# A change to a kernel

A Trainium2 kernel in raw Bass. Each change is traced through the code before it is run; then its result is given, and at the end why.

## The inputs

From the reference program:

~~~python
kernel_name = 'mk_sandwich_d2_jaxref_r8_a190e8'
~~~

The reference program's inputs, by name, type and shape:

~~~text
L0_attn_x: float32 [4, 1024, 128]
L0_attn_norm_w: float32 [128]
L0_attn_norm_b: float32 [128]
L0_attn_qkv_w: float32 [384, 128]
L0_attn_qkv_b: float32 [384]
L0_attn_proj_w: float32 [128, 128]
L0_attn_proj_b: float32 [128]
L0_ffn_w_up: float32 [512, 128]
L0_ffn_w_down: float32 [128, 512]
L1_attn_Wq: float32 [128, 128]
L1_attn_bq: float32 [128]
L1_attn_Wk: float32 [128, 128]
L1_attn_bk: float32 [128]
L1_attn_Wv: float32 [128, 128]
L1_attn_bv: float32 [128]
L1_attn_Wo: float32 [128, 128]
L1_attn_bo: float32 [128]
L1_ffn_Wg: float32 [128, 24]
L1_ffn_W1: float32 [24, 128, 512]
L1_ffn_b1: float32 [24, 512]
L1_ffn_W2: float32 [24, 512, 128]
L1_ffn_b2: float32 [24, 128]
L1_ffn_ln_hid_w: float32 [4, 512]
L1_ffn_ln_hid_b: float32 [4, 512]
L1_ffn_ln_out_w: float32 [128]
L1_ffn_ln_out_b: float32 [128]
~~~

## The kernel

This version passes the check below. Parts that the changes do not touch are left out, as marked.

~~~python
from contextlib import ExitStack
import numpy as np
import concourse.bass as bass
from concourse import mybir
F32 = mybir.dt.float32
BF16 = mybir.dt.bfloat16
I32 = mybir.dt.int32
ALU = mybir.AluOpType
ACT = mybir.ActivationFunctionType
AX = mybir.AxisListType
P = 128
B, L, D = 4, 1024, 128
T = B * L // P
TB = L // P
FF = 512
# ... lines 16 to 18 left out
EPS = 1e-5
LN_EPS = 1e-6
HEADS, HD = 16, 8
NQ = HEADS // 4
class Chain:
    def __init__(self, engine, sem):
        self.engine, self.sem, self.n = engine, sem, 0
# ... lines 26 to 38 left out
def finish_stats(nc, chain, st, mean, vn, t1, t2, n=D):
# ... lines 40 to 56 left out
def first_attention(nc, R, A):
    with ExitStack() as ctx:
        sb = lambda n, s, d=F32: ctx.enter_context(nc.sbuf_tensor(n, s, d))
        pb = lambda n: ctx.enter_context(nc.psum_tensor(n, [P, 512], F32))
        used = []
        sem = lambda n: used.append(ctx.enter_context(nc.semaphore(n))) or used[-1]
        X, ident, ones = R["X"], R["ident"], R["ones"]
        Y = sb("a_y", [P, T, D])
        Z = sb("a_z", [P, T, D + 4])
# ... lines 66 to 73 left out
        mean, v128, r1, r2, t1, t2 = (sb(f"a_s{i}", [P, T]) for i in range(6))
# ... lines 75 to 82 left out
        nmr = sb("a_nmr", [P, T])
# ... lines 84 to 91 left out
        w_in = sem("w_in")
        ident_done, ones_done = sem("ident_done"), sem("ones_done")
        var_done, std_done, z_done = sem("var_done"), sem("std_done"), sem("z_done")
# ... lines 95 to 101 left out
        r_ready, ln_done, nmr_done, y_done = sem("r_ready"), sem("ln_done"), sem("nmr_done"), sem("y_done")
        vs, ps = sem("a_vec"), sem("a_pool")
# ... lines 104 to 110 left out
        def _(act):
            for dst, src in ((wq, "wq_t"), (wk, "wk_t"), (wv, "wv"), (wvt, "wv_t"), (pj, "proj_t"),
                             (nw, "norm_w"), (nb, "norm_b"), (bvc, "bv")):
                act.dma_start(dst[:], A[src]).then_inc(w_in, 16)
            act.dma_start(rows[:], A["rows"]).then_inc(w_in, 16)
            act.dma_start(up[:], A["w_up"]).then_inc(w_in, 16)
            act.dma_start(dn[:], A["w_down"]).then_inc(w_in, 16)
            for b in range(B):
# ... lines 119 to 121 left out
                nc.scalar.activation(r2[:, tb], v128[:, tb], ACT.Sqrt, bias=R["c_eps2"],
                                     scale=(1.0 + EPS) / D).then_inc(std_done, 1)
            for k in range(2 * B):
                act.wait_ge(zt_mm, k + 1)
                nc.scalar.copy(ZT[:, k * CH:(k + 1) * CH], pT[k % 2][:]).then_inc(zt_done, 1)
            for b in range(B):
                act.wait_ge(nm_done, b + 1)
                nc.scalar.activation(W[:, b, :], pW[b][:, 0:P], ACT.Exp, bias=nm[:, b:b + 1],
                                     scale=1.0 / 32.0, accum_out=den[:, b:b + 1]).then_inc(exp_done, 1)
            def std(b):
                tb = slice(b * TB, (b + 1) * TB)
                act.wait_ge(var_done, B + b + 1)
                nc.scalar.activation(r1[:, tb], v128[:, tb], ACT.Sqrt, bias=R["c_eps"],
                                     scale=1.0 / D).then_inc(std_done, 1)
            def normed(b):
                act.wait_ge(nmr_done, b + 1)
                for t in range(b * TB, (b + 1) * TB):
                    y = nc.scalar.activation(Y[:, t, :], Y[:, t, :], ACT.Identity, bias=nmr[:, t:t + 1],
                                             scale=r1[:, t:t + 1])
                y.then_inc(y_done, 1)
# ... lines 142 to 148 left out
        def _(pool):
# ... lines 150 to 152 left out
            nc.gpsimd.memset(ones[:], 1.0).then_inc(ones_done, 1)
            nc.gpsimd.memset(Z[:, :, D:D + 1], 1.0).then_inc(ones_done, 1)
# ... lines 155 to 164 left out
            for b in range(B - 1):
                tb = slice(b * TB, (b + 1) * TB)
                pool.wait_ge(y_done, b + 1)
                nc.gpsimd.tensor_tensor(X[:, tb, :], X[:, tb, :], Y[:, tb, :], ALU.add).then_inc(ps, 1)
            pool.wait_ge(ps, B)
        @block.vector
        def _(v):
            c = Chain(v, vs)
            def fold_weights():
                v.wait_ge(w_in, 11 * 16)
# ... lines 175 to 189 left out
            def ternary():
                for w, out, k in ((up, R["up_t"], 0), (dn, R["down_t"], 1)):
                    c.run(nc.vector.tensor_scalar(pk[:], w[:], thr[:, 2 + k:3 + k], None, ALU.is_lt))
                    c.run(nc.vector.scalar_tensor_tensor(out[:], w[:], thr[:, k:k + 1], pk[:],
                                                         ALU.is_gt, ALU.subtract))
            def stats(b, src):
                tb = slice(b * TB, (b + 1) * TB)
                stats_of(nc, c, src[:, tb, :], st[:, tb, :], TB)
                finish_stats(nc, c, st[:, tb, :], mean[:, tb], v128[:, tb], t1[:, tb],
                             t2[:, tb]).then_inc(var_done, 1)
            def normed(b):
                tb = slice(b * TB, (b + 1) * TB)
                v.wait_ge(std_done, b + 1)
                c.mark(nc.vector.reciprocal(r2[:, tb], r2[:, tb]))
                nc.vector.reciprocal(r1[:, tb], r1[:, tb]).then_inc(r_ready, 1)
                c.wait()
                for t in range(b * TB, (b + 1) * TB):
                    z = nc.vector.tensor_scalar(Z[:, t, 0:D], X[:, t, :], mean[:, t:t + 1], r2[:, t:t + 1],
                                                ALU.subtract, ALU.mult)
                    if t % TB == TB - 1:
                        z.then_inc(z_done, 1)
            def score_max(b):
                v.wait_ge(s_mm, b + 1)
                c.run(nc.vector.tensor_reduce(nm[:, b:b + 1], pW[b][:, 0:P], AX.X, ALU.max, negate=True))
# ... lines 214 to 218 left out
            def n_copy(b):
# ... lines 220 to 223 left out
                nc.vector.tensor_tensor(Y[:, tb, :], Y[:, tb, :],
                                        pM[:, 2 * P:3 * P].unsqueeze(1).broadcast_to([P, TB, P]),
# ... lines 226 to 232 left out
            def scales(b):
                tb = slice(b * TB, (b + 1) * TB)
                v.wait_ge(std_done, B + b + 1)
                c.run(nc.vector.reciprocal(r1[:, tb], r1[:, tb]))
                nc.vector.scalar_tensor_tensor(nmr[:, tb], mean[:, tb], -1.0, r1[:, tb], ALU.mult,
                                               ALU.mult).then_inc(nmr_done, 1)
            v.wait_ge(ones_done, 5)
            v.wait_ge(x_in[0], 16)
            stats(0, X)
            for b in range(B):
                if b + 1 < B:
                    v.wait_ge(x_in[b + 1], 16)
                    stats(b + 1, X)
                normed(b)
# ... lines 247 to 255 left out
            nc.vector.scalar_tensor_tensor(rr[:], rows2[:, 1:2, :].broadcast_to([1, B, P]), float(L),
# ... lines 257 to 284 left out
            v.wait_ge(nmr_done, B)
            for t in range(T - TB, T):
                c.mark(nc.vector.tensor_scalar(Y[:, t, :], Y[:, t, :], r1[:, t:t + 1], nmr[:, t:t + 1],
                                               ALU.mult, ALU.add))
            c.wait()
            c.run(nc.vector.tensor_tensor(X[:, T - TB:, :], X[:, T - TB:, :], Y[:, T - TB:, :], ALU.add))
        @block.tensor
        def _(pe):
            mm = nc.tensor.matmul
# ... lines 294 to 296 left out
            mm(pM[0:1, 0:P], nb[:], wq[:], start=True, stop=True)
            mm(pM[0:1, P:2 * P], nb[:], wk[:], start=True, stop=True)
            mm(pM[:, 2 * P:2 * P + 1], wvt[:], nb[:], start=True, stop=True).then_inc(bias_mm, 1)
            for b in range(B):
                pe.wait_ge(z_done, b + 1)
                for k in range(2):
                    if 2 * b + k >= 2:
                        pe.wait_ge(zt_done, 2 * b + k - 1)
                    for j in range(4):
                        tr = nc.tensor.transpose(pT[k][:, j * P:(j + 1) * P], Z[:, b * TB + 4 * k + j, 0:D], ident[:])
                    tr.then_inc(zt_mm, 1)
                if b == 0:
                    pe.wait_ge(folded, 2)
                    pe.wait_ge(abs_done, 1)
                    mm(pM[:, 0:2], ones[:], ab[:], start=True, stop=True).then_inc(abs_mm, 1)
                for t in range(b * TB, (b + 1) * TB):
                    g = mm(pW[b][:, 0:D + 1], Z[:, t, 0:D], Z[:, t, 0:D + 1], start=t % TB == 0, stop=t % TB == TB - 1)
                g.then_inc(g_mm, 1)
            for b in range(B):
# ... lines 316 to 318 left out
                mm(pR[0:1, b * P:(b + 1) * P], Gs[:, b, D:D + 1], ident[:], start=True, stop=True)
                s_wk = mm(pT[1][0:1, b * P:(b + 1) * P], Gs[:, b, D:D + 1], wks[:], start=True, stop=True)
            s_wk.then_inc(r_mm, 1)
            pe.wait_ge(r_done, 2)
            def t1(b):
                if b >= 2:
                    pe.wait_ge(t1_done, b - 1)
                mm(pU[b % 2][:, 0:P], Gs[:, b, 0:D], wks[:], start=True, stop=False)
                mm(pU[b % 2][:, 0:P], gr[:, b, :], rows2[:, 1, :], start=False, stop=True).then_inc(t1_mm, 1)
            def score(b):
                pe.wait_ge(t1_done, b + 1)
                mm(pW[b][:, 0:P], wqs[:], T1[:, b, :], start=True, stop=False)
                mm(pW[b][:, 0:P], rows2[:, 0, :], rr[:, b, :], start=False, stop=True).then_inc(s_mm, 1)
            def m(b):
# ... lines 333 to 337 left out
                mm(pM[:, 0:P], W[:, b, :], pj[:], start=True, stop=True).then_inc(m_mm, 1)
            def n(b):
                pe.wait_ge(m_done, b + 1)
                mm(pM[:, P:2 * P], wv[:], Ms[:, b, :], start=True, stop=True)
                mm(pM[:, 2 * P:3 * P], bvb[:], Ms[:, b, :], start=True, stop=False)
                mm(pM[:, 2 * P:3 * P], ones[0:1, :], rows[:, 2, :], start=False, stop=True).then_inc(n_mm, 1)
            def output(b, k):
                if b >= 1:
                    pe.wait_ge(o_read, 2 * b + k - 1)
                for j in range(4):
                    t = b * TB + 4 * k + j
                    last = mm(pO[k][:, j * P:(j + 1) * P], ZT[:, t * P:(t + 1) * P], N1[:, b, :], start=True, stop=True)
                last.then_inc(o_mm, 1)
            t1(0)
            for b in range(B):
                if b + 1 < B:
                    t1(b + 1)
# ... lines 355 to 367 left out
def feed_forward(nc, R, A):
    with ExitStack() as ctx:
        sb = lambda n, s, d=F32: ctx.enter_context(nc.sbuf_tensor(n, s, d))
        pb = lambda n: ctx.enter_context(nc.psum_tensor(n, [P, 512], F32))
        used = []
        sem = lambda n: used.append(ctx.enter_context(nc.semaphore(n))) or used[-1]
        X, ident, ones = R["X"], R["ident"], R["ones"]
        Z = sb("f_z", [P, T, D])
# ... lines 376 to 378 left out
        O = sb("f_o", [P, T, D])
        st = sb("f_st", [P, T, 6])
        mean, v128, r1, r2, t1, t2, ssq, mean2, q1, q2, nmr = (sb(f"f_s{i}", [P, T]) for i in range(11))
        PARTS = (slice(0, 3 * TB), slice(3 * TB, T))
# ... lines 383 to 386 left out
        var_done, std_done, z_done, zt_mm, zt_done = (sem(n) for n in (
            "var_done", "std_done", "z_done", "zt_mm", "zt_done"))
# ... lines 389 to 393 left out
        vs, ps = sem("f_vec"), sem("f_pool")
        block = ctx.enter_context(nc.Block())
        @block.scalar
        def _(act):
            def std(b):
                tb = slice(b * TB, (b + 1) * TB)
                act.wait_ge(var_done, b + 1)
                nc.scalar.activation(r1[:, tb], v128[:, tb], ACT.Sqrt, bias=R["c_eps"], scale=1.0 / D)
                nc.scalar.activation(r2[:, tb], v128[:, tb], ACT.Sqrt, scale=1.0 / D).then_inc(std_done, 1)
            def zt(k):
                act.wait_ge(zt_mm, k + 1)
                nc.scalar.copy(ZT[:, k * CH:(k + 1) * CH], pT[k % 2][:]).then_inc(zt_done, 1)
            def deviations(part, ts):
                act.wait_ge(s_done, 2 * part + 1)
                nc.scalar.activation(q1[:, ts], ssq[:, ts], ACT.Sqrt, scale=1.0 / FF).then_inc(rms_done, 1)
                act.wait_ge(s_done, 2 * part + 2)
                nc.scalar.activation(q2[:, ts], v128[:, ts], ACT.Sqrt, bias=R["c_eps"], scale=1.0 / D).then_inc(rms_done, 1)
# ... lines 411 to 426 left out
            for t in range(2 * TB):
                u = nc.scalar.activation(Z[:, t, :], O[:, t, :], ACT.Identity, bias=nmr[:, t:t + 1],
                                         scale=q1[:, t:t + 1])
# ... lines 430 to 433 left out
        def _(pool):
# ... lines 435 to 443 left out
            nc.gpsimd.tensor_tensor(X[:, 2 * TB:3 * TB, :], X[:, 2 * TB:3 * TB, :], Z[:, 2 * TB:3 * TB, :], ALU.add
                                    ).then_inc(ps, 1)
            for b in range(2):
                tb = slice(b * TB, (b + 1) * TB)
                pool.wait_ge(u_done, b + 1)
                nc.gpsimd.tensor_tensor(X[:, tb, :], X[:, tb, :], Z[:, tb, :], ALU.add).then_inc(ps, 1)
            pool.wait_ge(ps, NCH + 3)
        @block.vector
        def _(v):
            c = Chain(v, vs)
            def stats(b):
                tb = slice(b * TB, (b + 1) * TB)
                stats_of(nc, c, X[:, tb, :], st[:, tb, :], TB)
                finish_stats(nc, c, st[:, tb, :], mean[:, tb], v128[:, tb], t1[:, tb],
                             t2[:, tb]).then_inc(var_done, 1)
            def normed(b):
                tb = slice(b * TB, (b + 1) * TB)
                v.wait_ge(std_done, b + 1)
                c.run(nc.vector.reciprocal(r1[:, tb], r1[:, tb]))
                c.run(nc.vector.tensor_tensor(r2[:, tb], r2[:, tb], r1[:, tb], ALU.mult))
                c.run(nc.vector.tensor_scalar(r2[:, tb], r2[:, tb], 1e-8, None, ALU.add))
                c.run(nc.vector.reciprocal(r2[:, tb], r2[:, tb]))
                c.run(nc.vector.tensor_tensor(r1[:, tb], r2[:, tb], r1[:, tb], ALU.mult))
                for t in range(b * TB, (b + 1) * TB):
                    z = nc.vector.tensor_scalar(Z[:, t, :], X[:, t, :], mean[:, t:t + 1], r1[:, t:t + 1],
                                                ALU.subtract, ALU.mult)
                    if t % TB == TB - 1:
                        z.then_inc(z_done, 1)
# ... lines 472 to 487 left out
            def scales(part, ts):
                c.wait()
                v.wait_ge(q_read, (NCH - 2, NCH)[part])
                finish_stats(nc, c, st[:, ts], mean2[:, ts], v128[:, ts], t1[:, ts], t2[:, ts]).then_inc(s_done, 1)
# ... lines 492 to 494 left out
                c.run(nc.vector.tensor_tensor(t1[:, ts], q1[:, ts], q1[:, ts], ALU.mult))
                v.wait_ge(s_done, 2 * part + 1)
                nc.vector.tensor_tensor(v128[:, ts], v128[:, ts], t1[:, ts], ALU.mult).then_inc(s_done, 1)
# ... lines 498 to 500 left out
                nc.vector.scalar_tensor_tensor(nmr[:, ts], mean2[:, ts], -1.0, q1[:, ts], ALU.mult,
                                               ALU.mult).then_inc(scale_done, 1)
            def output_normed(b):
                for t in range(b * TB, (b + 1) * TB):
                    u = nc.vector.tensor_scalar(Z[:, t, :], O[:, t, :], mean2[:, t:t + 1], q1[:, t:t + 1],
                                                ALU.subtract, ALU.mult)
                return u
            stats(0)
            normed(0)
            for b in range(1, B):
                stats(b)
            for k in range(NCH):
                if k % 2 == 0 and k // 2 + 1 < B:
                    normed(k // 2 + 1)
# ... lines 515 to 525 left out
            c.run(nc.vector.tensor_tensor(X[:, T - TB:, :], X[:, T - TB:, :], Z[:, T - TB:, :], ALU.add))
        @block.tensor
        def _(pe):
            mm = nc.tensor.matmul
            def transposes(k):
                pe.wait_ge(z_done, k // 2 + 1)
                if k >= 2:
                    pe.wait_ge(zt_done, k - 1)
                for j in range(4):
                    tr = nc.tensor.transpose(pT[k % 2][:, j * P:(j + 1) * P], Z[:, 4 * k + j, :], ident[:])
                tr.then_inc(zt_mm, 1)
            def up(k):
                pe.wait_ge(zt_done, k + 1)
                for f in range(FC):
# ... lines 540 to 542 left out
                    mm(pU[f % 2][:], R["up_t"][:, f * P:(f + 1) * P], ZT[:, k * CH:(k + 1) * CH],
                       start=True, stop=True).then_inc(up_mm, 1)
            def down(k):
# ... lines 546 to 548 left out
                for j in range(4):
                    for f in range(FC):
                        last = mm(pD[k % 2][:, j * P:(j + 1) * P], H[:, k % 2, f, j * P:(j + 1) * P],
                                  R["down_t"][:, f * P:(f + 1) * P], start=f == 0, stop=f == FC - 1)
                last.then_inc(down_mm, 1)
            def sums(k):
# ... lines 555 to 557 left out
                for j in range(4):
                    last = mm(pQ[k % 2][:, j:j + 1], SQ[:, k % 3, 0, j * P:(j + 1) * P], ones[:, 0:1],
# ... lines 560 to 582 left out
UNITS = B * NQ
def second_projections(nc, R, A, S):
    with ExitStack() as ctx:
        sb = lambda n, s, d=F32: ctx.enter_context(nc.sbuf_tensor(n, s, d))
        pb = lambda n: ctx.enter_context(nc.psum_tensor(n, [P, 512], F32))
        used = []
        sem = lambda n: used.append(ctx.enter_context(nc.semaphore(n))) or used[-1]
        X, ident = R["X"], R["ident"]
        Z = sb("b_z", [P, T, D])
# ... lines 592 to 594 left out
        bab = sb("b_bab", [P, 4])
        bv = sb("b_bv", [P, P])
        cs = sb("b_cs", [P, 2, L])
        blk = sb("b_blk", [P, HEADS], BF16)
        ta, tb_, q, r = (sb(f"b_{n}", [P, 2, CH]) for n in ("ta", "tb", "q", "r"))
        sq = sb("b_sq", [P, 2, CH], BF16)
        parts = sb("b_parts", [P, 4, 3, L], BF16)
        N2 = sb("b_n2", [HEADS, 2, B * L])
        m2 = sb("b_m2", [HEADS, L])
        sh = sb("b_sh", [HEADS, B, L], BF16)
        kmax, mmax = sb("b_kmax", [HEADS, B]), sb("b_mmax", [HEADS, B])
# ... lines 606 to 612 stand in the diff
        pN, pV = pb("b_pn"), pb("b_pv")
        (w_in, var_done, std_done, z_done, zt_mm, zt_done, ab_mm, ab_read, q_done, hi_done, r_done, mid_done,
         lo_done, sq_done, n_mm, n_read, v_mm, v_read, m2_done, sh_done, m_done, pad_done, pad_out, pad_in, sh_out,
         ok_done, ok_mm) = (sem("b_" + n) for n in (
             "w_in", "var_done", "std_done", "z_done", "zt_mm", "zt_done", "ab_mm", "ab_read", "q_done", "hi_done",
# ... lines 618 to 624 stand in the diff
        @block.sync
        def _(sp):
            for dst, src in ((wab, "w_ab"), (wv, "wv1_t"), (bab, "b_ab"), (cs, "cos_sin"), (blk, "head_sum")):
                sp.dma_start(dst[:], A[src]).then_inc(w_in, 16)
            sp.dma_start(bv[:], A["bv1"].partition_broadcast(P)).then_inc(w_in, 16)
            sp.wait_ge(pad_in, 16)
            for b in range(B):
                for a in range(2):
                    r0 = 64 * a + ROW_SHIFT
                    for w in range(2):
                        sp.dma_start(S["qk"[w]][b, r0:r0 + 16].rearrange("r n h t -> r n (h t)"),
                                     pad[16 * w:16 * w + 16, :].unsqueeze(1).broadcast_to([16, NQ, 2 * L])
                                     ).then_inc(pad_out, 16)
            def stack(i, t0, nt):
# ... lines 639 to 641 left out
                for run, (g, count) in enumerate(RUNS):
                    for half in range(2):
                        rows = slice(64 * half, 64 * half + 64)
                        dst = S["qk"[w]][b, 64 * half + 8 * g:64 * half + 8 * (g + count), :, :, t0:t0 + nt]
                        if w == 0:
                            src = parts[rows, slot(i), run:run + 1, t0:t0 + nt].broadcast_to([64, count, nt])
# ... lines 648 to 667 left out
            shift_row(B - 1)
            sp.wait_ge(sh_out, B * 2 * 16)
            for i in range(4):
                sp.wait_ge(part_out[i], (B // 2 + i // 3) * 6 * 16)
        @block.scalar
        def _(act):
            def std(b):
                tb = slice(b * TB, (b + 1) * TB)
                act.wait_ge(var_done, b + 1)
                nc.scalar.activation(r1[:, tb], v128[:, tb], ACT.Sqrt, bias=R["c_eps"],
                                     scale=1.0 / D).then_inc(std_done, 1)
# ... lines 679 to 684 stand in the diff
            def norms(i):
                k, w = i // 2, i % 2
                act.wait_ge(n_mm, i + 1)
                nc.scalar.copy(N2[:, w, k * CH:(k + 1) * CH], pN[32 * w:32 * w + HEADS, :]).then_inc(n_read, 1)
            def mid(i):
# ... lines 690 to 695 stand in the diff
                    std(k // 2 + 1)
                if k + 1 < NCH:
# ... lines 698 to 703 stand in the diff
                    nc.scalar.copy(part(i, 0), q[:, i % 2, :]).then_inc(hi_done, 1)
                    if i >= 1:
                        mid(i - 1)
                    if i >= 2:
                        act.wait_ge(n_mm, i - 1)
                    nc.scalar.square(sq[:, i % 2, :], q[:, i % 2, :]).then_inc(sq_done, 1)
                    if i >= 2:
                        norms(i - 2)
                    if i % 4 == 2 and i >= 6:
                        shift(i // 4 - 1)
            mid(2 * NCH - 1)
            norms(2 * NCH - 2)
            norms(2 * NCH - 1)
            shift(B - 1)
        @block.gpsimd
        def _(pool):
            clear_semaphores(pool, R)
            nc.gpsimd.memset(pad[:], 0.0).then_inc(pad_done, 1)
            pool.wait_ge(pad_done, 1)
            pool.dma_start(pad[16:19, :], A["ones_row"]).then_inc(pad_in, 16)
            def last_part(i):
                pool.wait_ge(mid_done, i + 1)
                nc.gpsimd.tensor_tensor(part(i, 2), r[:, i % 2, :], part(i, 1),
                                        ALU.subtract).then_inc(lo_done, 1)
# ... lines 728 to 736 left out
            last_part(2 * NCH - 1)
        @block.vector
        def _(v):
            c = Chain(v, vs)
            def stats(b):
                tb = slice(b * TB, (b + 1) * TB)
                stats_of(nc, c, X[:, tb, :], st[:, tb, :], TB)
                finish_stats(nc, c, st[:, tb, :], mean[:, tb], v128[:, tb], t1[:, tb],
                             t2[:, tb]).then_inc(var_done, 1)
            def normed(b):
# ... lines 747 to 757 stand in the diff
                if i >= 2:
                    v.wait_ge(q_done, i - 1)
                v.wait_ge(ab_mm, i + 1)
                nc.vector.scalar_tensor_tensor(ta[:, i % 2, :], pA[i % 2][:], bab[:, 2 * w:2 * w + 1],
# ... lines 762 to 774 stand in the diff
                    v.wait_ge(mid_done, i - 1)
                    v.wait_ge(lo_done, i - 1)
                nc.vector.tensor_tensor(r[:, i % 2, :], q[:, i % 2, :], part(i, 0),
                                        ALU.subtract).then_inc(r_done, 1)
            def bounds(b):
                tb = slice(b * L, (b + 1) * L)
                v.wait_ge(n_read, 4 * b + 4)
                c.run(nc.vector.tensor_reduce(kmax[:, b:b + 1], N2[:, 1, tb], AX.X, ALU.max))
                if b >= 1:
                    v.wait_ge(sh_done, b)
                nc.vector.tensor_scalar(m2[:], N2[:, 0, tb], kmax[:, b:b + 1], None, ALU.mult).then_inc(m2_done, 1)
            def shifts(b):
                v.wait_ge(m_done, b + 1)
                c.mark(nc.vector.tensor_reduce(mmax[:, b:b + 1], m2[:], AX.X, ALU.max))
                nc.vector.tensor_scalar(sh[:, b, :], m2[:], -1.0, None, ALU.mult).then_inc(sh_done, 1)
            stats(0)
# ... lines 791 to 805 stand in the diff
                if i % 4 == 2 and i >= 6:
                    bounds(i // 4 - 1)
                if i % 4 == 3 and i >= 7:
                    shifts(i // 4 - 1)
            bounds(B - 1)
            shifts(B - 1)
            c.wait()
            c.run(nc.vector.tensor_reduce(ok[:, 0:1], mmax[:], AX.X, ALU.max))
            nc.vector.tensor_scalar(ok[:, 1:2], ok[:, 0:1], MAX_SHIFT / SCALE, None, ALU.is_le).then_inc(ok_done, 1)
            v.wait_ge(ok_mm, 1)
            c.run(nc.vector.tensor_scalar(R["flag"], pN[0:1, 0:1], HEADS - 0.5, None, ALU.is_lt))
        @block.tensor
        def _(pe):
            mm = nc.tensor.matmul
            def transposes(k):
                pe.wait_ge(z_done, k // 2 + 1)
                if k >= 2:
                    pe.wait_ge(zt_done, k - 1)
                for j in range(4):
                    tr = nc.tensor.transpose(pT[k % 2][:, j * P:(j + 1) * P], Z[:, 4 * k + j, :], ident[:])
                tr.then_inc(zt_mm, 1)
            def norms(i):
# ... lines 828 to 831 left out
                mm(pN[q0:q0 + HEADS, :], blk[:], sq[:, i % 2, :], start=True, stop=True).then_inc(n_mm, 1)
            transposes(0)
            pe.wait_ge(w_in, 6 * 16)
            for k in range(NCH):
                pe.wait_ge(zt_done, k + 1)
                for w in range(2):
                    i = 2 * k + w
                    if i >= 2:
                        pe.wait_ge(ab_read, 2 * i - 2)
                    zt = ZT[:, k * CH:(k + 1) * CH]
                    mm(pA[i % 2][:], wab[:, 2 * w, :], zt, start=True, stop=True)
                    mm(pB[i % 2][:], wab[:, 2 * w + 1, :], zt, start=True, stop=True).then_inc(ab_mm, 1)
                    if w == 0:
# ... lines 845 to 852 stand in the diff
                    if i >= 2:
                        norms(i - 2)
            norms(2 * NCH - 2)
            norms(2 * NCH - 1)
            pe.wait_ge(n_read, 2 * NCH)
            pe.wait_ge(ok_done, 1)
            mm(pN[0:1, 0:1], ok[:, 1:2], R["ones"][0:HEADS, 0:1], start=True, stop=True).then_inc(ok_mm, 1)
        R["used"] = used
def exact_maxima(nc, R, S):
    with ExitStack() as ctx:
        sb = lambda n, s, d=F32: ctx.enter_context(nc.sbuf_tensor(n, s, d))
        sem = lambda n: ctx.enter_context(nc.semaphore(n))
# ... lines 865 to 870 left out
        qk_in, s_mm, max_done, t_mm, parts_done, shift_out, vs = (sem("m_" + n) for n in (
# ... lines 872 to 878 left out
        def _(sp):
            slow = sp.value_load(R["flag"], min_val=0, max_val=1)
            with sp.If(slow > 0):
                for u in range(UNITS):
                    b, n = u // NQ, u % NQ
# ... lines 884 to 891 left out
        def _(v):
            slow = v.value_load(R["flag"], min_val=0, max_val=1)
            with v.If(slow > 0):
                with v.Fori(0, UNITS) as n:
                    for i in range(NS):
                        v.wait_ge(s_mm, n * NS + (i + 1))
                        nc.vector.tensor_reduce(mt[:, i // 4, i % 4:i % 4 + 1], pS[i % 2][:], AX.X,
                                                ALU.max, negate=True).then_inc(max_done, 1)
                    v.wait_ge(t_mm, n + 1)
                    nc.vector.tensor_copy(neg[:], pT[0:4, :]).then_inc(vs, 1)
                    v.wait_ge(vs, n * 5 + 1)
                    nc.vector.tensor_copy(parts[:, 0, :], neg[:]).then_inc(vs, 1)
                    v.wait_ge(vs, n * 5 + 2)
                    nc.vector.tensor_tensor(rest[:], neg[:], parts[:, 0, :], ALU.subtract).then_inc(vs, 1)
                    v.wait_ge(vs, n * 5 + 3)
                    nc.vector.tensor_copy(parts[:, 1, :], rest[:]).then_inc(vs, 1)
                    v.wait_ge(vs, n * 5 + 4)
                    nc.vector.tensor_tensor(rest[:], rest[:], parts[:, 1, :], ALU.subtract).then_inc(vs, 1)
                    v.wait_ge(vs, n * 5 + 5)
# ... lines 911 to 934 left out
HU = NQ
G = HU * TB
# ... lines 937 to 940 left out
GT = T // GR
# ... lines 942 to 945 left out
NB = NE // EB
TPB = 3
NT = NB * TPB
# ... lines 949 to 965 left out
def gather(nc, R, k, dst, rows, idx, op=ALU.bypass):
# ... lines 967 to 1014 left out
class Choice:
    def __init__(self, nc, v, c, R, W, pair):
        self.nc, self.v, self.c, self.R, self.W, self.pair = nc, v, c, R, W, pair
# ... lines 1018 to 1020 left out
    def prefixes(self):
        nc, c, W = self.nc, self.c, self.W
        for k in range(2):
            c.mark(nc.vector.tensor_tensor(W.M[:, :, k, :], self.R["iota"].unsqueeze(1).broadcast_to([P, 2 * GT, NE]),
                                           self.eidx[:, :, k:k + 1].broadcast_to([P, 2 * GT, NE]), ALU.is_equal))
# ... lines 1026 to 1038 left out
    def gates(self):
        nc, c, W = self.nc, self.c, self.W
        self.v.wait_ge(self.R["ex_done"], self.pair + 1)
        c.run(nc.vector.tensor_reduce(W.zs, self.EX[:, :, 0:NE], AX.X, ALU.add))
# ... lines 1043 to 1047 left out
    def values(self):
        nc, c, W = self.nc, self.c, self.W
        self.v.wait_ge(self.R["pos_read"], 2 * self.pair + 2)
        c.run(nc.vector.tensor_reduce(W.p2, W.LP, AX.X, ALU.add))
# ... lines 1052 to 1064 left out
        c.run(nc.vector.tensor_tensor(W.VAL[:, :, :, 0], W.tok.unsqueeze(2).broadcast_to([P, 2 * GT, 2]), W.valid, ALU.mult))
        c.mark(nc.vector.tensor_tensor(W.VAL[:, :, :, 2], W.g, W.gs.unsqueeze(2).broadcast_to([P, 2 * GT, 2]), ALU.mult))
# ... lines 1067 to 1071 left out
    def spread(self, h):
# ... lines 1073 to 1077 left out
        nc.vector.tensor_tensor(W.HOT[h % n], W.pos.unsqueeze(1).broadcast_to([P, 2 * GT, ROWS]),
                                q.unsqueeze(2).broadcast_to([P, 2 * GT, ROWS]), ALU.is_equal).then_inc(self.R["hot_done"], 1)
        nc.vector.tensor_tensor(
            W.PAY[h % n], W.M[:, hs, :, :].rearrange("p i k e -> p (i k) e").unsqueeze(2).broadcast_to([P, 2 * GT, 3, NE]),
            W.VAL[:, hs, :, :].rearrange("p i k q -> p (i k) q").unsqueeze(3).broadcast_to([P, 2 * GT, 3, NE]),
            ALU.mult).then_inc(self.R["hot_done"], 1)
    def map_rows(self, h, bank):
        nc, R, MAP = self.nc, self.R, self.W.MAP
# ... lines 1086 to 1094 left out
        nc, R = self.nc, self.R
# ... lines 1096 to 1100 left out
def position_products(nc, R, W, bank, h, i):
    o = bank[:, i * 2 * NE:(i + 1) * 2 * NE]
    mm = nc.tensor.matmul
    mm(o, R["before"], W.M[:, h % 2 * GT + i, :, :].rearrange("p k e -> p (k e)"), start=True, stop=False)
    mm(o, R["onesb"], W.PF[:, h % 2, i, :], start=False, stop=False)
    last = mm(o[:, NE:2 * NE], R["onesb"], W.PF[:, h % 2, GT, 0:NE], start=False, stop=True)
# ... lines 1107 to 1134 left out
class LateChain:
    def __init__(self, nc, v, c, R, OT, banks):
        self.nc, self.v, self.c, self.R, self.OT, self.banks = nc, v, c, R, OT, banks
        self.st, self.top, self.ix, self.low, self.LG = (R[n] for n in ("l_st", "l_top", "l_ix", "l_low", "l_lg"))
        self.mean, self.v128, self.r1, self.t1, self.t2 = R["l_small"]
    def read(self, p, i):
        nc, R = self.nc, self.R
# ... lines 1142 to 1145 left out
        if i == 1:
            if p:
                self.v.wait_ge(R["x_out"], 16 * p)
            op = nc.vector.tensor_tensor(R["SO"][:], bank[:].rearrange("p (t d) -> p t d", t=TH),
                                         R["bo"][:].unsqueeze(1).broadcast_to([P, TH, D]), ALU.add)
# ... lines 1151 to 1156 left out
    def statistics(self, src):
        stats_of(self.nc, self.c, src, self.st, TH)
        self.c.run(finish_stats(self.nc, self.c, self.st[:], self.mean, self.v128, self.t1, self.t2))
# ... lines 1160 to 1162 left out
    def inverse_deviation(self):
        rsqrt(self.nc, self.c, self.v128, self.r1, self.t1, 1.0 / D, EPS)
    def output_normed(self):
        SO = self.R["SO"]
        for t in range(TH):
            self.c.mark(self.nc.vector.tensor_scalar(SO[:, t, :], SO[:, t, :], self.mean[:, t:t + 1], self.r1[:, t:t + 1],
                                                     ALU.subtract, ALU.mult))
        self.c.wait()
    def residual(self, p):
        x = self.R["X"][:, self.tiles(p), :]
        self.c.run(self.nc.vector.tensor_tensor(x, x, self.R["SO"][:], ALU.add))
        self.statistics(x)
    def normed(self, p):
        for t in range(TH):
            y = self.nc.vector.tensor_scalar(self.R["SO"][:, t, :], self.R["X"][:, self.tiles(p).start + t, :],
                                             self.mean[:, t:t + 1], self.r1[:, t:t + 1], ALU.subtract, ALU.mult)
        y.then_inc(self.R["yb_done"], 1)
    def choices(self, p):
        nc, c, R = self.nc, self.c, self.R
# ... lines 1182 to 1190 left out
        c.mark(nc.vector.tensor_tensor(ex[:, :, :, 0:NE], grouped(self.LG[:]),
                                       grouped(self.top[:, :, 0:1]).broadcast_to([P, 2, 2, NE]), ALU.subtract))
        c.run(nc.vector.tensor_tensor(ex[:, :, :, NE:NE + 1], grouped(self.top[:, :, 1:2]),
                                      grouped(self.top[:, :, 0:1]), ALU.subtract))
# ... lines 1195 to 1202 left out
def second_scores(nc, R, A, S):
    with ExitStack() as ctx:
        sb = lambda n, s, d=F32: ctx.enter_context(nc.sbuf_tensor(n, s, d))
        sem = lambda n: ctx.enter_context(nc.semaphore(n))
# ... lines 1207 to 1226 left out
        v_zero, c_done, w_in, b_in, b_done, one_done, split_done = (sem("s_" + n) for n in (
            "v_zero", "c_done", "w_in", "b_in", "b_done", "one_done", "split_done"))
        vs = sem("s_vec")
# ... lines 1230 to 1238 left out
        def _(sp):
# ... lines 1240 to 1246 left out
            for n in range(HB * NQ):
                if n >= 2:
                    sp.wait_ge(scores, 2 * TB * (n - 1))
                load(n // NQ, n % NQ)
                if n == 1:
                    sp.dma_start(R["wo"][:], A["wo_t"]).then_inc(w_in, 16)
                    sp.dma_start(R["bo"][:], A["bo"].partition_broadcast(P)).then_inc(w_in, 16)
                    sp.dma_start(R["wg"][:], A["w_gate"]).then_inc(w_in, 16)
                    sp.dma_start(bf, A["b12"]).then_inc(b_in, 16)
                    sp.dma_start(R["lnh"][:], A["ln_hid"]).then_inc(R["ln_in"], 16)
                    sp.dma_start(W1[:], A["w1"].rearrange("e d f -> d e f")).then_inc(R["w_in"], 16)
                    w2(slice(0, EARLY))
                if n % NQ == NQ - 1 and n >= 2 * NQ - 1:
                    token_rows(sp, R, n // NQ - 1)
# ... lines 1261 to 1264 left out
        def _(act):
            def half(k, first):
                for g in range(G):
                    for pair in range(2):
                        act.wait_ge(scores, k * (2 * G) + (2 * g + pair + 1))
                        if pair == 0 and (g >= 4 or not first):
                            act.wait_ge(av_done, k * G + (g - 3))
                        nc.scalar.activation(E[g % 4][:, 2 * pair:2 * pair + 2, :],
                                             pS[pair][:].rearrange("p (a s) -> p a s", a=2),
                                             ACT.Exp, scale=SCALE).then_inc(exp_done, 1)
# ... lines 1275 to 1281 left out
        def _(pool):
# ... lines 1283 to 1303 left out
            nc.gpsimd.tensor_tensor(bd, bf, BS[:], ALU.subtract).then_inc(split_done, 1)
# ... lines 1305 to 1308 left out
            nc.gpsimd.tensor_tensor(bd[64:P, :], bd[64:P, :], BS[64:P, :], ALU.subtract).then_inc(split_done, 1)
# ... lines 1310 to 1321 left out
        def _(v):
            c = Chain(v, vs)
# ... lines 1324 to 1327 left out
            def stage(n):
                nc.vector.tensor_copy(V4[n % 2][:, :, :, 0:HD],
                                      R["V"][:, n // NQ % B * NQ + n % NQ, :, :].rearrange("p t (h e) -> p t h e", h=4)
                                      ).then_inc(v_staged, 1)
            def centre(w, total):
                n = w.shape[1]
                c.run(nc.vector.tensor_reduce(total, w, AX.X, ALU.add))
                return nc.vector.scalar_tensor_tensor(w, total.unsqueeze(2).broadcast_to([P, n, FF]), -1.0 / FF, w,
                                                      ALU.mult, ALU.add)
            def half(k):
# ... lines 1338 to 1343 left out
                for hu in range(HU):
                    v.wait_ge(av_done, k * G + TB * (hu + 1))
                    nc.vector.tensor_copy(AS[hu % 2][:], acc[hu % 2][:]).then_inc(acc_read, 1)
                    if k * NQ + hu + 2 < HB * NQ:
                        stage(k * NQ + hu + 2)
# ... lines 1349 to 1366 left out
                    nc.vector.tensor_tensor(O[:, :, col:col + 32].rearrange("p t (h e) -> p t h e", h=4),
                                            o[:, :, :, 0:HD], rec[:].unsqueeze(3).broadcast_to([P, 4, 4, HD]),
                                            ALU.mult).then_inc(o_done, 1)
                    if k and hu == 0:
# ... lines 1371 to 1373 left out
                        chain.normed(p)
# ... lines 1375 to 1393 left out
            v.wait_ge(w_in, 48)
            v.wait_ge(b_in, 16)
            centre(bf[:, 0:FF].unsqueeze(1), bsum).then_inc(b_done, 1)
            for k in range(HB):
                if k == 1:
                    v.wait_ge(R["w_in"], 16)
                half(k)
        @block.tensor
        def _(pe):
            def score(k, first, g, pair):
# ... lines 1404 to 1406 left out
                if g >= 1 or not first:
                    pe.wait_ge(exp_done, k * (2 * G) + (2 * g - 1 + pair))
# ... lines 1409 to 1414 left out
            def av(k, first, g):
                c, hu, j = g // TB, g // TB, g % TB
                if j == 0:
                    pe.wait_ge(v_staged, k * NQ + (c + 1))
                    if hu >= 2 or not first:
                        pe.wait_ge(acc_read, k * HU + (hu - 1))
                pe.wait_ge(exp_done, k * (2 * G) + (2 * g + 2))
# ... lines 1422 to 1425 left out
            def transposes(k, first, hu):
                pe.wait_ge(acc_read, k * HU + (hu + 1))
                if hu >= 2 or not first:
                    pe.wait_ge(o_done, k * HU + (hu - 1))
                if hu % 2 == 0 and not first:
# ... lines 1431 to 1468 left out
            def half(k, first):
                unrolled = isinstance(k, int) and k >= UNROLLED
                for g in range(G):
                    score(k, first, g, 0)
                    if g >= 2 or not first:
                        av(k, first, g - 2)
                    score(k, first, g, 1)
                    if g % TB == 4 and (g > TB or not first):
                        if unrolled:
                            routes_read(k - (g < TB), (g // TB - 1) % HU)
                        transposes(k, first, g // TB - 1)
                    for step, i, halves in LATE:
                        if g == step and not first:
                            pe.wait_ge(o_done, k * HU + halves)
# ... lines 1483 to 1489 stand in the diff
            routes_read(HB - 1, HU - 1)
            transposes(HB - 1, False, HU - 1)
def token_rows(sp, R, p):
    t = p % B * TH
    sp.wait_ge(R["yb_done"], p + 1)
    sp.dma_start(R["x_tokens"][p // B][t:t + TH].rearrange("t p d -> p t d"), R["SO"][:]).then_inc(R["x_out"], 16)
    t = p % B * TB + p // B * TH
    sp.dma_start(R["x_rows"][t:t + TH].rearrange("t p d -> p t d"), R["X"][:, t:t + TH, :]).then_inc(R["x_saved"], 16)
def expert_layers(nc, R, A, DR):
    with ExitStack() as ctx:
        sb = lambda n, s, d=F32: ctx.enter_context(nc.sbuf_tensor(n, s, d))
        pb = lambda n: ctx.enter_context(nc.psum_tensor(n, [P, 512], F32))
        sem = lambda n: ctx.enter_context(nc.semaphore(n))
        X, ident, W1, W2 = R["X"], R["ident"], R["W1"], R["W2"]
# ... lines 1504 to 1510 left out
        values = R["V"][:].rearrange("p n t e -> p (n t e)")
# ... lines 1512 to 1516 left out
        spare = X[:].rearrange("p t d -> p (t d)")
# ... lines 1518 to 1525 left out
        ssq, r1 = (free[:, 2 * D + NT * i:2 * D + NT * (i + 1)] for i in range(2))
# ... lines 1527 to 1531 left out
        w_in, yn_in = sem("e_w_in"), [sem(f"e_yn_in{i}") for i in range(2)]
# ... lines 1533 to 1539 left out
        vs = sem("e_vec")
# ... lines 1541 to 1548 left out
        def _(sp):
# ... lines 1550 to 1576 left out
            sp.dma_start(lno, A["ln_out"].partition_broadcast(P)).then_inc(w_in, 16)
# ... lines 1578 to 1606 left out
        def _(pool):
            token_numbers(nc, pool, R, W, 1)
            def inputs(first, end):
                for n in range(first, end):
                    if n % NB == 0 or n == first:
# ... lines 1612 to 1616 left out
            def partners_added(first, end):
                h = first // NB
                pool.wait_ge(h_out[h], 16 * NT)
                for t in range(first * TPB, end * TPB):
                    gather(nc, R, place("h", h, t - h * NT), row(t), DR["h"][h].rearrange("t p f -> (t p) f"),
                           IDX[:, h, 1, t - h * NT:t - h * NT + 1], ALU.add)
            def partners(first, end):
                h = first // NB
                pool.wait_ge(h_out[h], 16 * NT)
                pool.wait_ge(R["rows_done"], GR)
                for t in range(first * TPB, end * TPB):
# ... lines 1628 to 1631 left out
            def results(first, end):
                h = first // GT
# ... lines 1634 to 1639 left out
                for i in range(first - h * GT, end - h * GT):
# ... lines 1641 to 1684 left out
        def _(pe):
            mm = nc.tensor.matmul
# ... lines 1687 to 1694 left out
            def up(n):
# ... lines 1696 to 1698 left out
                for j in range(TPB):
# ... lines 1700 to 1703 left out
                    for q, e in enumerate(experts):
                        mm(pH[m % 2][32 * q:32 * q + 32, :], XT[n % 2][:, j * P + 32 * q:j * P + 32 * q + 32],
                           W1[:, e, :], start=True, stop=False)
                    for q, e in enumerate(experts):
                        last = mm(pH[m % 2][32 * q:32 * q + 32, :], I3[:, e:e + 1].broadcast_to([P, 32]),
# ... lines 1709 to 1720 left out
            def down(m, c):
                eb, out = m % NB, pY[m % 2]
                if c == 0:
# ... lines 1724 to 1727 left out
                    for e in range(EB):
                        mm(out[0:ROWS, e * D:(e + 1) * D], I3[:, eb * EB + e:eb * EB + e + 1].broadcast_to([P, ROWS]),
                           BS[:, FF:FF + D], start=e == 0, stop=False, skip_group_check=True)
                pe.wait_ge(ht_done, FC * m + c + 1)
                for e in range(EB):
                    last = mm(out[0:ROWS, e * D:(e + 1) * D], HT[c][:, e * ROWS:(e + 1) * ROWS], W2[:, eb * EB + e, c, :],
# ... lines 1734 to 1767 left out
        def _(act):
            def xt(n):
# ... lines 1770 to 1772 left out
                nc.scalar.copy(XT[n % 2][:], pX[:, 0:TPB * P]).then_inc(xt_done, 1)
            def hidden(n):
                if n + 1 < NU:
                    xt(n + 1)
                for j in range(TPB):
# ... lines 1778 to 1783 left out
                    nc.scalar.activation(row(m), pH[m % 2][:], ACT.Copy,
                                         scale=G128[:, n // NB, m % NT:m % NT + 1]).then_inc(hs_done, 1)
# ... lines 1786 to 1794 left out
            def root(m):
                act.wait_ge(sq_done, TPB * (m + 1))
                ts = slice(m % NB * TPB, (m % NB + 1) * TPB)
                nc.scalar.activation(r1[:, ts], ssq[:, ts], ACT.Sqrt, bias=R["c_ln_eps"],
                                     scale=1.0 / FF).then_inc(std_done, 1)
# ... lines 1800 to 1803 left out
            def relu(m, ahead):
                h = m // NB
                for c in range(FC):
# ... lines 1807 to 1811 left out
                    for cols, slots in ((slice(0, TPB * ROWS), slice(0, ROWS)), (slice(TPB * ROWS, EB * ROWS), slice(ROWS, P))):
                        r = nc.scalar.activation(HT[c][:, cols].rearrange("p (j s) -> p j s", j=TPB), src[:, :, slots],
                                                 ACT.Relu, bias=lnh[:, 1, h, c:c + 1], scale=lnh[:, 0, h, c:c + 1])
# ... lines 1815 to 1843 left out
            for i, (h, half, eps) in enumerate(ROOTS):
                ts = slice(half * GT // 2, (half + 1) * GT // 2)
                act.wait_ge(ov_done, i + 1)
                nc.scalar.activation(or1[:, ts], ov[:, ts], ACT.Sqrt, bias=R["c_ln_eps" if eps == LN_EPS else "c_eps"],
                                     scale=1.0 / D).then_inc(od_done, 1)
        @block.vector
        def _(v):
            c = Chain(v, vs)
# ... lines 1852 to 1859 left out
            def normed(m):
                ts = slice(m % NB * TPB, (m % NB + 1) * TPB)
                v.wait_ge(std_done, m + 1)
                c.run(nc.vector.reciprocal(r1[:, ts], r1[:, ts]))
                for t in range(m * TPB, (m + 1) * TPB):
                    y = nc.vector.tensor_scalar(row(t), row(t), r1[:, t % NT:t % NT + 1], None, ALU.mult)
                y.then_inc(n_done, 1)
            def result(m):
# ... lines 1868 to 1871 left out
                nc.vector.tensor_tensor(YS[m % 2][:], pY[m % 2][0:ROWS, :].rearrange("p (e d) -> p e d", e=EB),
                                        G96[0:ROWS, h, eb * EB:(eb + 1) * EB].unsqueeze(2).broadcast_to([ROWS, EB, D]),
                                        ALU.mult).then_inc(ys_done, 1)
            def normalise(h, half, eps):
# ... lines 1876 to 1888 left out
                for i in range(n):
                    y, t = YN(h, half)[:, i, :], half * n + i
                    c.mark(nc.vector.tensor_scalar(y, y, omean[:, t:t + 1], or1[:, t:t + 1], ALU.subtract, ALU.mult))
# ... lines 1892 to 1943 left out
            v.wait_ge(w_in, 16)
# ... lines 1945 to 1995 left out
def build(nc, A, out):
    with ExitStack() as ctx:
        sb = lambda n, s, d=F32: ctx.enter_context(nc.sbuf_tensor(n, s, d))
        consts = sb("consts", [P, 8])
        R = {
            "X": sb("x_res", [P, T, D]), "ident": sb("ident", [P, P]), "ones": sb("ones", [P, P]),
            "c_eps": consts[:, 0:1], "c_eps2": consts[:, 1:2], "c_ln_eps": consts[:, 2:3],
        }
# ... lines 2004 to 2008 left out
        R["V"] = sb("v_all", [P, UNITS, TB, 32])
# ... lines 2010 to 2012 left out
        R["w_in"] = ctx.enter_context(nc.semaphore("experts_in"))
# ... lines 2014 to 2091 left out
~~~

## The check

Each version is built for the chip and then run in the instruction-level simulator with its race detector on. The run must end, and the outputs must be finite and agree with the reference within bounds. A version can fail by a data race, a semaphore race, a deadlock, NaN or inf, wrong values, a read of memory that it has not written, or a refusal by the build. The simulator fills memory that was never written with NaN and refuses most reads of bytes that still belong to an earlier tile.

## Change 1, to the kernel above

~~~diff
--- before.py
+++ after.py
@@ -606,7 +606,7 @@
         ok = sb("b_ok", [HEADS, 2])
         pad = sb("b_pad", [32, 2 * L], BF16)
         st = sb("b_st", [P, T, 6])
-        mean, v128, r1, t1, t2 = (sb(f"b_s{i}", [P, T]) for i in range(5))
+        mean, v128, r1, t1, t2, nmr = (sb(f"b_s{i}", [P, T]) for i in range(6))
         pT = [pb("b_pt0"), pb("b_pt1")]
         pA = [pb("b_pa0"), pb("b_pa1")]
         pB = [pb("b_pb0"), pb("b_pb1")]
@@ -618,7 +618,7 @@
              "r_done", "mid_done", "lo_done", "sq_done", "n_mm", "n_read", "v_mm", "v_read", "m2_done", "sh_done",
              "m_done", "pad_done", "pad_out", "pad_in", "sh_out", "ok_done", "ok_mm"))
         part_out = [sem(f"b_part_out{i}") for i in range(4)]
-        vs = sem("b_vec")
+        vs, nmr_done = sem("b_vec"), sem("b_nmr_done")
         slot = lambda i: 2 * (i // 4 % 2) + i % 2
         part = lambda i, n: parts[:, slot(i), n, (i // 2 % 2) * CH:(i // 2 % 2 + 1) * CH]
         block = ctx.enter_context(nc.Block())
@@ -679,6 +679,16 @@
             def zt(k):
                 act.wait_ge(zt_mm, k + 1)
                 nc.scalar.copy(ZT[:, k * CH:(k + 1) * CH], pT[k % 2][:]).then_inc(zt_done, 1)
+            def normed(b):
+                act.wait_ge(nmr_done, b + 1)
+                for t in range(b * TB, (b + 1) * TB):
+                    z = nc.scalar.activation(Z[:, t, :], X[:, t, :], ACT.Identity, bias=nmr[:, t:t + 1],
+                                             scale=r1[:, t:t + 1])
+                z.then_inc(z_done, 1)
+            def value(k):
+                act.wait_ge(v_mm, k + 1)
+                nc.scalar.copy(R["V"][:, (k // 2) * NQ:(k // 2 + 1) * NQ, 4 * (k % 2):4 * (k % 2) + 4, :],
+                               pV[:].rearrange("p (t n e) -> p n t e", t=4, n=NQ)).then_inc(v_read, 1)
             def shift(b):
                 act.wait_ge(m2_done, b + 1)
                 nc.scalar.activation(m2[:], m2[:], ACT.Sqrt).then_inc(m_done, 1)
@@ -690,6 +700,7 @@
                 act.wait_ge(r_done, i + 1)
                 nc.scalar.copy(part(i, 1), r[:, i % 2, :]).then_inc(mid_done, 1)
             std(0)
+            normed(0)
             zt(0)
             for k in range(NCH):
                 if k % 2 == 0 and k // 2 + 1 < B:
@@ -698,6 +709,10 @@
                     zt(k + 1)
                 for w in range(2):
                     i = 2 * k + w
+                    if w == 1:
+                        value(k)
+                        if k % 2 == 0 and k // 2 + 1 < B:
+                            normed(k // 2 + 1)
                     act.wait_ge(q_done, i + 1)
                     if i >= 8 and i % 4 < 2:
                         act.wait_ge(part_out[slot(i)], (i // 8) * 6 * 16)
@@ -747,11 +762,8 @@
                 tb = slice(b * TB, (b + 1) * TB)
                 v.wait_ge(std_done, b + 1)
                 c.run(nc.vector.reciprocal(r1[:, tb], r1[:, tb]))
-                for t in range(b * TB, (b + 1) * TB):
-                    z = nc.vector.tensor_scalar(Z[:, t, :], X[:, t, :], mean[:, t:t + 1], r1[:, t:t + 1],
-                                                ALU.subtract, ALU.mult)
-                    if t % TB == TB - 1:
-                        z.then_inc(z_done, 1)
+                nc.vector.scalar_tensor_tensor(nmr[:, tb], mean[:, tb], -1.0, r1[:, tb], ALU.mult,
+                                               ALU.mult).then_inc(nmr_done, 1)
             def rotate(i):
                 k, w = i // 2, i % 2
                 t0 = (k % 2) * CH
@@ -762,13 +774,6 @@
                                                cs[:, 0, t0:t0 + CH], ALU.add, ALU.mult).then_inc(ab_read, 1)
                 nc.vector.scalar_tensor_tensor(tb_[:, i % 2, :], pB[i % 2][:], bab[:, 2 * w + 1:2 * w + 2],
                                                cs[:, 1, t0:t0 + CH], ALU.add, ALU.mult).then_inc(ab_read, 1)
-            def value(k):
-                v.wait_ge(v_mm, k + 1)
-                nc.vector.tensor_tensor(
-                    R["V"][:, (k // 2) * NQ:(k // 2 + 1) * NQ, 4 * (k % 2):4 * (k % 2) + 4, :],
-                    pV[:].rearrange("p (t n e) -> p n t e", t=4, n=NQ),
-                    bv[:].rearrange("p (n e) -> p n e", n=NQ).unsqueeze(2).broadcast_to([P, NQ, 4, 32]),
-                    ALU.add).then_inc(v_read, 1)
             def remainder(i):
                 v.wait_ge(hi_done, i + 1)
                 if i >= 2:
@@ -791,15 +796,12 @@
             normed(0)
             v.wait_ge(w_in, 6 * 16)
             rotate(0)
-            value(0)
             for i in range(2 * NCH):
                 b = i // 4 + 1
                 if i % 4 == 0 and b < B:
                     stats(b)
                 if i + 1 < 2 * NCH:
                     rotate(i + 1)
-                    if i % 2 == 1:
-                        value((i + 1) // 2)
                 remainder(i)
                 if i % 4 == 1 and b < B:
                     normed(b)
@@ -845,8 +847,9 @@
                         if k >= 1:
                             pe.wait_ge(v_read, k)
                         for j in range(4):
+                            mm(pV[:, j * P:(j + 1) * P], R["ones"][0:1, :], bv[0:1, :], start=True, stop=False)
                             last = mm(pV[:, j * P:(j + 1) * P], ZT[:, (4 * k + j) * P:(4 * k + j + 1) * P], wv[:],
-                                      start=True, stop=True)
+                                      start=False, stop=True)
                         last.then_inc(v_mm, 1)
                     if w == 1 and k + 1 < NCH:
                         transposes(k + 1)
@@ -1483,7 +1486,8 @@
                             late_products(nc, pe, R, OT, k, i, pX[0])
                     if unrolled:
                         routes(k, g)
-            pe.wait_ge(w_in, 48)
+                    if first and g == G - 1:
+                        pe.wait_ge(w_in, 48)
             over_halves(pe, half)
             av(HB - 1, False, G - 2)
             av(HB - 1, False, G - 1)
~~~

### Trace

1. The diff, hunk by hunk.
 - Second projections gain `nmr` [P, T] (32 fp32, 128 bytes per partition) and a semaphore `b_nmr_done`.
 - ACT gains `normed(b)`, which waits `nmr_done`, writes Z from X, nmr and r1, and increments z_done. It also gains `value(k)`, which waits `v_mm`, copies pV to R["V"], and increments v_read.
 - ACT calls `normed(0)` after `std(0)`. In the loop at w == 1 it calls `value(k)` and, for even k, `normed(k // 2 + 1)`, ahead of `act.wait_ge(q_done, i + 1)`.
 - Vector `normed(b)` now writes nmr and increments nmr_done instead of writing Z.
 - Vector `value` and its two calls go.
 - PE adds a bias matmul, ones[0:1] by bv[0:1], with start=True into each pV column block. The ZT product becomes start=False.
 - In second scores the PE wait `w_in` 48 moves into `half`, at the end of the first half.

2. Writers of the new operands. In vector `normed`, `c.run(nc.vector.reciprocal(r1...))` finishes before `scalar_tensor_tensor(nmr...)` is issued, and the latter carries `.then_inc(nmr_done, 1)`. ACT waits nmr_done b+1 before reading nmr and r1. The value (X·r1 − mean·r1) equals (X − mean)·r1. Each b writes its own eight tiles of Z, so no earlier transpose of Z is overwritten. The increment sits on the eighth ACTIVATE only. The Trainium skill's PSUM page gives ScalarE a strict FIFO queue, so the last of the eight is a sound place for it. r1 has its reciprocal before any ACT read. No race here.

3. Bias product. lhsT is [1,128] and rhs [1,128], which gives [128,128] with bv[n] in every row. `bv` is loaded by partition_broadcast, so row 0 is written, and PE waits `w_in` 6*16 before the loop. pV's column order within a block is (n e), the order `bv` had in the removed add. Could the start of block j+1 spoil block j? On the skill's PSUM page, `first_mm` clears bits over the bank and not data. Block j is complete when block j+1 starts, and each second matmul finds the bits its own bias matmul has just set. The sum is right.

4. ACT `value`. It reads [P,4,4,32] of PSUM fp32 and writes SBUF with the same shape, three free dimensions as before. ScalarE may read PSUM. PE's `pe.wait_ge(v_read, k)` now counts ACT's copies, one per k, so reuse of pV stays guarded. The removed vector `value` took its `v_mm` wait along, and the ACT version repeats it.

5. Start of the pipeline. Vector: stats(0) gives var_done 1. ACT std(0) gives std_done 1. Vector normed(0) gives nmr_done 1. ACT normed(0) gives z_done 1. PE transposes(0) gives zt_mm 1, and ACT zt(0) gives zt_done 1. PE, past its w_in wait, issues the i = 0 products, ab_mm 1, then the four pV blocks, v_mm 1. For i = 1 it gives ab_mm 2, with no ab_read wait below i = 2, then transposes(1), which needs only z_done 1. That gives zt_mm 2.

6. First trip on ACT, k = 0. `std(k // 2 + 1)` waits var_done 2. Vector has run rotate(0) on ab_mm 1, and its loop at i = 0 runs stats(1), so var_done 2 comes. `zt(1)` waits zt_mm 2, which comes, giving zt_done 2. At w = 0, i = 0: q_done 1, copy `part(0, 0)`, hi_done 1, then the square. Vector at i = 0 goes on with rotate(1) on ab_mm 2, and remainder(0) on hi_done 1. All met.

7. ACT at w = 1, i = 1, in the order of the new code:
 - `value(0)` waits v_mm 1, met.
 - `if k % 2 == 0 and k // 2 + 1 < B` is 0 and 1 < 4, so `normed(1)` runs. Its first line is `act.wait_ge(nmr_done, b + 1)`, which is nmr_done ≥ 2.
 - Only after that come `act.wait_ge(q_done, 2)` and `nc.scalar.copy(part(i, 0), ...).then_inc(hi_done, 1)`, the increment that takes hi_done to 2.

 Does vector give nmr_done 2 without hi_done 2?

8. Vector at i = 1: b = 1 // 4 + 1 = 1. `i % 4 == 0` is false, so no stats. rotate(2) waits q_done 1 and ab_mm 3. PE at i = 2 waits zt_done 2 (met in step 6) and ab_read 2 (rotate(0) made both), so ab_mm reaches 3 and rotate(2) passes. Next in the text is `remainder(i)`, that is remainder(1), whose first line is `v.wait_ge(hi_done, i + 1)`, hi_done ≥ 2. Only after it stands `if i % 4 == 1 and b < B: normed(b)`, the one call that would raise nmr_done to 2.

9. The two waits face each other. ACT holds at nmr_done ≥ 2 with hi_done = 1. Vector holds at hi_done ≥ 2 with nmr_done = 1. Each engine runs its own program in order, so neither passes. Can another increment free one? In the printed lines nmr_done is raised only in vector `normed`, and hi_done only by the ACT copy. The vector loop and the ACT loop around these calls are both printed. Some Pool lines are left out, but Pool's printed `last_part` increments lo_done, and nothing shows it raising hi_done.

10. In the passing version, `normed(1)` on vector needed std_done 2, which ACT raised at the head of k = 0. ACT had no wait on normed(1) before the i = 1 copy, since zt(2) falls in trip k = 1. The cycle is therefore new, made by placing ACT's `normed` ahead of the `hi_done` copy of i = 1.

11. Second scores. wo, bo and wg are issued at n == 1, before any scores wait in `sp`, and give 48. The wait now comes at g = 31 of the first half. Late products run only when `not first`, and thus follow it. `over_halves` is not printed, but nothing seen reads wo or wg earlier.

12. Weighing. The arithmetic, the bank bits and the moved w_in wait hold on the printed lines. The cycle ACT normed(1) → nmr_done 2 → vector remainder(1) → hi_done 2 → ACT copy of i = 1 depends on no timing and is met in the first trip of second projections, before any output there. The forecast is a deadlock.

Verdict before the run: it deadlocks (chance of passing: 3 in 100).

### Result

The version deadlocked.

~~~text
DeadlockException: Deadlock detected!
simulate(): machine quiescent with 21 timeline(s) still parked — deadlock:
  core 0 I-1662: parked on SemWait { wait: SyncWait { sync_type: semaphore, id: 171, ant_name: Some("b_lo_done"), wait_mode: sem_ge_imm, wait_value: Some(3), wait_reg: None }, receive_overhead_ns: 0 }
  core 0 I-1776: parked on SemWait { wait: SyncWait { sync_type: semaphore, id: 191, ant_name: Some("b_nmr_done"), wait_mode: sem_ge_imm, wait_value: Some(2), wait_reg: None }, receive_overhead_ns: 8 }
  core 0 I-2001: parked on SemWait { wait: SyncWait { sync_type: semaphore, id: 170, ant_name: Some("b_mid_done"), wait_mode: sem_ge_imm, wait_value: Some(1), wait_reg: None }, receive_overhead_ns: 35 }
[cut]
~~~

## Trying a fix

Step 9 of the trace found this cycle. The `b_nmr_done` wait for 2 is ACT's `normed(1)`, parked before its i = 1 `hi_done` copy. `b_mid_done` 1 is Pool's `last_part(0)`, since `mid(0)` follows that copy; `b_lo_done` 3 likely waits downstream. The list is cut.

~~~diff
--- before.py
+++ after.py
@@ -712,6 +712,4 @@
                     if w == 1:
                         value(k)
-                        if k % 2 == 0 and k // 2 + 1 < B:
-                            normed(k // 2 + 1)
                     act.wait_ge(q_done, i + 1)
                     if i >= 8 and i % 4 < 2:
@@ -727,4 +725,6 @@
                     if i % 4 == 2 and i >= 6:
                         shift(i // 4 - 1)
+                    if w == 1 and k % 2 == 0 and k // 2 + 1 < B:
+                        normed(k // 2 + 1)
             mid(2 * NCH - 1)
             norms(2 * NCH - 2)
~~~

At i = 1, 5 and 9 ACT now makes its copy, `mid`, square and `norms` before waiting for `nmr_done`, so vector passes `remainder(i)` and reaches `normed`. The call still precedes `zt(2)`, `zt(4)` and `zt(6)`, which need the new Z tiles. The PE steps before them use earlier tiles. No count or space total changes. Left-out PE and Pool waits, the bias product and the moved `w_in` wait remain the risk. Chance of passing: 88 in 100.

The patched version passed the check.

The run confirms that moving the call ends the deadlock, and that the bias product and the moved `w_in` wait pass the check beside it; the patched version was not run on a chip. It cures the fault and keeps the change, giving up only the issue of `normed` ahead of the copy, `mid` and the square, and of `norms` where it runs. The cause states Pool's `last_part(0)` as fact, though lines that could hold the same wait are left out. The forecast lists `norms` at i = 1, but `if i >= 2:` skips it there.

## Why change 1 failed

Each engine meets its waits in program order, so a wait must not stand ahead of an increment that the producing engine needs before it can satisfy that wait. The rule comes from the code. Before the change Vector wrote Z itself and ACT had no `nmr_done` wait ahead of the copy. The Trainium skill's page on hangs names unsatisfiable waits as a cause, so a chip would hang too (not run).

The trace in hindsight. The forecast was right, and steps 7 to 9 decided it. Step 12's "before any output there" does not hold on the printed code, since the `sp` DMAs of `pad` into `S["qk"]` wait only for pad_in and not for this cycle. The "q_done 1" of steps 6 and 8 rests on left-out lines, since the printed `rotate` raises only ab_read; the ACT wait found in the failing run, which stands after the i = 0 copy, is consistent with it. Step 9 rests partly on unseen Pool lines. The failing run answers its doubt: had an unseen line raised hi_done to 2, Vector could have gone on to `normed(1)`. Step 11 rests on the unseen `over_halves`. The patched version keeps the bias matmul, the ACT `value` copy and the moved w_in wait and passes, which settles step 11 for the simulator only.

To carry over. When work moves to another engine, check that its new wait does not stand ahead of an increment which the producing engine needs before it can reach the call that satisfies that wait.
